# A change to a kernel

A Trainium2 kernel in raw Bass. Each change is traced through the code before it is run; then its result is given, and at the end why.

## The inputs

From the reference program:

~~~python
kernel_name = 'mk_adaln_ffn_d4_seqx_r8_fb1cd3'
~~~

The reference program's inputs, by name, type and shape:

~~~text
x: float32 [4, 256, 256]
fside_BxSxS_0: float32 [4, 256, 256]
cond_512: float32 [4, 64]
L0_cond_w: float32 [256]
L0_cond_u: float32 [256]
L0_ffn_w_gate: float32 [1024, 256]
L0_ffn_w_up: float32 [1024, 256]
L0_ffn_w_down: float32 [256, 1024]
L1_cond_w: float32 [256]
L1_cond_u: float32 [256]
L1_ffn_rw1: float32 [256, 128]
L1_ffn_rw2: float32 [128, 8]
L1_ffn_w1: float32 [8, 256, 1024]
L1_ffn_b1: float32 [8, 1024]
L1_ffn_w2: float32 [8, 1024, 256]
L1_ffn_b2: float32 [8, 256]
L2_cond_w: float32 [256]
L2_cond_u: float32 [256]
L2_ffn_wq_gate: int32 [704, 256]
L2_ffn_s_gate: float32 [704]
L2_ffn_wq_up: int32 [704, 256]
L2_ffn_s_up: float32 [704]
L2_ffn_wq_down: int32 [256, 704]
L2_ffn_s_down: float32 [256]
L3_cond_w: float32 [256]
L3_cond_u: float32 [256]
L3_ffn_ln_w: float32 [256]
L3_ffn_ln_b: float32 [256]
L3_ffn_W1: float32 [1024, 256]
L3_ffn_b1: float32 [1024]
L3_ffn_W2: float32 [256, 1024]
L3_ffn_b2: float32 [256]
~~~

## The kernel

This version passes the check below. Parts that the changes do not touch are left out, as marked.

~~~python
from contextlib import ExitStack
import concourse.bass as bass
from concourse import mybir
P = 128
ALU = mybir.AluOpType
ACT = mybir.ActivationFunctionType
F32 = mybir.dt.float32
F32R = mybir.dt.float32r
BF16 = mybir.dt.bfloat16
I32 = mybir.dt.int32
I16 = mybir.dt.int16
U32 = mybir.dt.uint32
AX = mybir.AxisListType
MAGIC = 1.5 * 2.0 ** 23
def bass_adaln_ffn_stack(nc: bass.Bass, A, out: bass.AP):
    B, S, C = A["x_bsc"].shape[0], 256, 256
    NT = B * S
    T = NT // P
    KC = C // P
# ... lines 20 to 27 left out
    H3 = 1024
    HC3 = H3 // P
    NB = C // 32
    RING = 3
    TILES = (2 * NT + E) // P + E
    with ExitStack() as ctx:
# ... lines 34 to 37 left out
        x = sb("x", [P, T, C])
# ... lines 39 to 46 left out
        y1 = sb("y1", [P, T, C])
# ... lines 48 to 53 left out
        big = sb("big", [P, 16384])
# ... lines 55 to 60 left out
        identb = sb("identb", [P, P], BF16)
        pick = sb("pick", [P, P], BF16)
        onesf = sb("onesf", [P, P])
        magic = sb("magic", [P, 2])
        w3T = sb("w3T", [P, 2, KC * H3], BF16)
        ps = [ctx.enter_context(nc.psum_tensor(f"bank{i}", [P, 512], F32)) for i in range(8)]
        wgu = big[:, 0:4096].rearrange("p (m k h) -> p m k h", m=2, k=KC)
        wd = big[:, 4096:6144].rearrange("p (c n) -> p c n", c=HC0)
        wgu_t = big[:, 6144:8192].bitcast(BF16).rearrange("p (m k h) -> p m k h", m=2, k=KC)
        wd_t = big[:, 8192:9216].bitcast(BF16).rearrange("p (c n) -> p c n", c=HC0)
        z = big[:, 9216:13312].rearrange("p (t h) -> p t h", t=4)
        q0T = big[:, 13312:14336].bitcast(BF16).rearrange("p (k t) -> p k t", k=KC)
        q2T = [big[:, w:w + 512].bitcast(BF16).rearrange("p (c t) -> p c t", c=HC0) for w in (14336, 14848)]
# ... lines 74 to 76 left out
        dc = [w3T[:, k].bitcast(F32) for k in range(2)]
        r0 = [big[:, 13312:14336], big[:, 14336:15360], yT[:, 0], yT[:, 0]]
        swept = [(df, db, nf, nb), (yT[:, 0], yT[:, 1], big[:, 11264:12288], big[:, 12288:13312])]
        swept += [swept[0], swept[0]]
        gv0 = [gv, big[:, 15360:16384], gv, gv]
        decay0 = [decay, big[:, 9216:9216 + NT + 1], decay, decay]
        silu0 = big[:, 15360:16384].rearrange("p (b n) -> p b n", b=2)
        W2_AT = KC * HI
        EW = W2_AT + IC * C
        hT = [yT[:, k].rearrange("p (c t) -> p c t", c=IC) for k in range(2)]
        W1_AT = RING * EW + NT
        b1r = big[0:E, W1_AT:W1_AT + HI]
        b1s = big[:, W1_AT + W2_AT:W1_AT + W2_AT + IC * TILES].rearrange("p (c j) -> p c j", c=IC)
        w1c = [w3T[:].rearrange("p m n -> p (m n)").bitcast(F32), big[:, W1_AT:W1_AT + W2_AT], y1[:].rearrange("p t c -> p (t c)")]
        gcT = big[0:2 * E, RING * EW:RING * EW + NT]
        yr = [y1[:], g[:, 0].rearrange("p k (a c) -> p (k a) c", c=C)]
# ... lines 93 to 96 left out
        brf = scr[:, 5120:6400]
        lnb = scr[:, 6400:6656]
        br = scr[:, 6656:7296].bitcast(BF16)
        G = T // 2
        h2T = [big[:, 1536 * j:1536 * (j + 1)].rearrange("p (c t) -> p c t", c=HC2) for j in range(2)]
        silu2 = [big[:, 13824 + 512 * j:14336 + 512 * j] for j in range(3)]
        y3 = [big[:, 3840 + 512 * j:4352 + 512 * j] for j in range(2)]
        res = big[:, 4864:5888].bitcast(BF16).rearrange("p (t c) -> p t c", t=T)
        xh = big[:, 5888:6400].rearrange("p (t c) -> p t c", t=2)
        hb = big[:, 6400:6656].bitcast(BF16).rearrange("p (t c) -> p t c", t=2)
        hq = [big[:, 6656 + 256 * j:6912 + 256 * j].bitcast(BF16).rearrange("p (t c) -> p t c", t=2) for j in range(2)]
        hqT = [big[:, 7168 + 256 * j:7424 + 256 * j].bitcast(BF16).rearrange("p (k t) -> p k t", k=KC) for j in range(2)]
        a3 = [big[:, 7680 + 512 * j:8192 + 512 * j].bitcast(BF16) for j in range(2)]
        gl3 = [big[:, 8704 + 512 * j:9216 + 512 * j].bitcast(BF16) for j in range(2)]
        m3 = big[:, 9728:10752]
# ... lines 112 to 117 stand in the diff
        w3q = v[:].rearrange("p k t -> p (k t)").bitcast(BF16).rearrange("p (m n) -> p m n", m=2)
        r3t = g[:, 1].rearrange("p k t -> p (k t)").rearrange("p (t c) -> p t c", t=T)
        ss = small[:, 0:8]
        amax = small[:, 8:16]
        r_ = small[:, 16:24]
        ax = small[:, 24:32]
        kq = small[:, 32:40]
        fx = small[:, 40:56].rearrange("p (m t) -> p m t", m=2)
        wsum = small[:, 56:59]
        wmean = small[:, 59:62]
        wscale = small[:, 62:65]
        rw1 = sb("rw1", [P, KC, P])
        rw2 = sb("rw2", [P, E])
        cb = sb("cb", [2 * E, C])
        xg = sb("xg", [P, 3, C])
        ygT = sb("ygT", [P, 2, KC, P])
        nident = ygT[:, 0, 0]
        yo = sb("yo", [P, 2, C])
        squares0 = [xg[:, j // 2].bitcast(BF16)[:, (j % 2) * C:(j % 2 + 1) * C] for j in range(6)] + \
                   [yo[:, 0].bitcast(BF16)[:, j * C:(j + 1) * C] for j in range(2)]
        zeros = sb("zeros", [P, C])
        tri = sb("tri", [P, P])
        Y1 = nc.dram_tensor("token_rows", (1 + NT, C), F32, kind="Internal").ap()
        YG = nc.dram_tensor("slot_outputs", (TILES * P, C), F32, kind="Internal").ap()
# ... lines 142 to 186 left out
        NAMES = """zeroed ld_sgu ld_v ld_small ld_w ld_w3 ld_cb y1_ready y1_tr cum_ready pos_ready
# ... lines 188 to 192 left out
            silu_ready z_ready sq2 amax2 rms2_in rms2_pow scale2 q2_magic q2_tr q2T_ready
            down_ready x_l0 sig1 yT_ready rh_ready rh_gelu logits lg_shift lg_exp masks_ready             gate_ready gcT_tr gcT_ready ps1_ready ps2_ready bias_ready l1_done             w3q w3t w3_copy l2_int xt2_tr sig2 y2_ready y2h_ready y2T_ready gu2_ready silu2_ready h2_ready down2 x_l2             r3_tr r3_copy sig3 y3_ready var3 pow3 hq3 hq3_tr hq3T u3_ready a3_ready g3_ready q3_ready
            q3_tr q3T_ready d3_ready ob_ready x_done stored w3_copy2 r3_copy2 bias_added br_ready b1_ready ld_b1 b1_turned b1s_ready w1_ready y1_stored a_ready b_ready rows_ps rows_ready ek_free zero_row""".split()
        s = {n: sem(n) for n in NAMES}
        ld_xg = [sem(f"ld_xg_{i}") for i in range(3)]
        yg_stored = [sem(f"yg_stored_{i}") for i in range(2)]
        ld_yr = [sem(f"ld_yr_{i}") for i in range(T)]
        block = ctx.enter_context(nc.Block())
        HP2 = HC2 // 2
        turns = ["x0"]
        for p in range(G):
            turns += [(p, c, m) for c in range(HP2) for m in range(2)]
            if p == 0:
                turns += ["x1", "x2"]
# ... lines 207 to 212 stand in the diff
            n = turns.index(turn) - 3
            if n < 0:
                return None
            last = turns[n]
            if isinstance(last, str):
                return "sig2", int(last[1]) + 1
            return ("h2_ready" if last[2] else "silu2_ready"), HP2 * last[0] + last[1] + 1
        def tile_cols(i):
            return slice(i * P, (i + 1) * P)
        def down_bank(i):
            return ps[4][:, 0:C] if i == T - 1 else ps[2][:, (i % 2) * C:(i % 2 + 1) * C]
        def add_down(dve, ve, i):
            dve.wait_ge(s["down_ready"], i + 1 if i >= T - 2 else 2 * (i // 2) + 2)
            ve.scalar_tensor_tensor(x[:, i], down_bank(i), fx[:, 1, i:i + 1], x[:, i],
                                    ALU.mult, ALU.add).then_inc(s["x_l0"], 1)
        def transpose_w3(pe, te):
            pe.wait_ge(s["w3q"], 2)
            for b in range(4):
                bank = ps[b][:].bitcast(BF16)
                for j in range(8):
                    if b < 2:
                        src = w3q[:, 0, j * C + b * P:j * C + (b + 1) * P]
                    else:
                        c, k = 4 * (b - 2) + j // 2, j % 2
                        src = w3q[:, 1, k * H3:(k + 1) * H3].rearrange("p (i r) -> p r i", r=HC3)[:, c]
                    ins = te.transpose(bank[:, j * P:(j + 1) * P], src, identb[:])
                ins.then_inc(s["w3t"], 1)
        @block.sync
        def _(sp):
            sp.dma_start(cond[:], A["cond"].unsqueeze(0).to_broadcast([P, B, A["cond"].shape[1]])).then_inc(s["ld_small"], 16)
# ... lines 243 to 258 left out
            for e in range(E):
# ... lines 260 to 264 left out
                at = (e % RING) * EW
                sp.dma_start(big[:, at:at + W2_AT].rearrange("p (k i) -> p k i", k=KC),
                             A["moe_w1"][e].rearrange("(k p) i -> p k i", p=P)).then_inc(s["ld_w"], 16)
                sp.dma_start(big[:, at + W2_AT:at + EW].rearrange("p (c n) -> p c n", c=IC),
# ... lines 269 to 271 left out
            for i in range(T):
                sp.wait_ge(s["x_done"], i + 1)
# ... lines 274 to 276 left out
        def _(pool):
            gp = nc.gpsimd
            steps = [0]
            def link(ins):
                steps[0] += 1
                ins.then_inc(s["pool_step"], 1)
                pool.wait_ge(s["pool_step"], steps[0])
# ... lines 284 to 313 left out
            gp.tensor_copy(identb[:], identf[:]).then_inc(s["consts"], 1)
# ... lines 315 to 334 left out
            link(gp.memset(pick[:], 0.0))
            for row in (0, 64, 96):
                link(gp.memset(pick[row:row + 1, :], 1.0))
            pool.wait_ge(s["ld_l3rows"], 16 * 5)
            link(gp.tensor_copy(br, brf))
            link(gp.tensor_tensor(brf[64:P], brf[64:P], br[64:P], ALU.subtract))
            link(gp.tensor_copy(br[64:P], brf[64:P]))
            link(gp.tensor_tensor(brf[96:P], brf[96:P], br[96:P], ALU.subtract))
            gp.tensor_copy(br[96:P], brf[96:P]).then_inc(s["br_ready"], 1)
# ... lines 344 to 356 left out
            for p in range(G):
                power(p, s["var3"], p + 1, r_[:, 2 * p:2 * p + 2], ss[:, 2 * p:2 * p + 2], s["pow3"])
        @block.scalar
        def _(act):
            sc = nc.scalar
            steps = [0]
            def link(ins):
                steps[0] += 1
                ins.then_inc(s["act_step"], 1)
                act.wait_ge(s["act_step"], steps[0])
# ... lines 367 to 377 left out
            def decay_of(n):
                if n >= 2:
                    act.wait_ge(s["swept"], 4 if n == 2 else 12)
                sc.activation(decay0[n], template, ACT.Copy, scale=ew[:, n // KC, n % KC:n % KC + 1]).then_inc(s["decay_ready"], 1)
# ... lines 382 to 388 left out
            def ternary(m):
                src = wgu[:, m] if m < 2 else wd
                dst = wgu_t[:, m] if m < 2 else wd_t
                link(sc.activation(src, src, ACT.Identity, bias=magic[:, 0:1], scale=wscale[:, m:m + 1]))
                sc.activation(dst, src, ACT.Sign, bias=magic[:, 1:2]).then_inc(s["w_ternary"], 1)
# ... lines 394 to 396 left out
            for b in range(B):
                ins = sc.activation(decay[:, b * S + 1:(b + 1) * S], tf[:, 2, b:b + 1].to_broadcast([P, S - 1]), ACT.Copy,
# ... lines 399 to 402 left out
            for b in range(B):
                ins = sc.activation(template[:, b * S + 1:(b + 1) * S], tf[:, 2, b:b + 1].to_broadcast([P, S - 1]), ACT.Copy)
# ... lines 405 to 415 left out
            link(sc.activation(y0t, x[:], ACT.Sigmoid))
            act.wait_ge(s["tf2_ready"], 2)
            for b in range(B):
                yb = y0t[:, 2 * b:2 * b + 2]
                sc.activation(yb, yb, ACT.Copy, scale=tf[:, 0, b:b + 1]).then_inc(s["sx_ready"], 1)
# ... lines 421 to 434 left out
            sc.preload_act_table(ACT.Silu)
            act.wait_ge(s["scale_ready"], 1)
            for i in range(T):
                sc.activation(y0t[:, i], y0t[:, i], ACT.Identity, bias=magic[:, 0:1],
                              scale=kq[:, i:i + 1]).then_inc(s["q_magic"], 1)
            decay_of(3)
            def silu(i):
                for h in range(2):
# ... lines 443 to 446 left out
                    sc.activation(silu0[:, n % 2], ps[6 - 2 * (n % 2)][:], ACT.Silu,
# ... lines 448 to 453 left out
            def offset(i):
                act.wait_ge(s["scale2"], i // 2 + 1)
                sc.activation(z[:, i % 4], z[:, i % 4], ACT.Identity, bias=magic[:, 0:1],
                              scale=kq[:, i:i + 1]).then_inc(s["q2_magic"], 1)
            def evict(i):
                for h in range(2):
# ... lines 460 to 462 left out
                    sc.activation(q2T[i % 2][:, 4 * h:4 * h + 4], ps[h][:].rearrange("p (c t) -> p c t", c=4),
                                  ACT.Identity, bias=magic[:, 1:2]).then_inc(s["q2T_ready"], 1)
# ... lines 465 to 485 left out
            sc.preload_act_table(ACT.Sigmoid)
            for i in range(T):
                act.wait_ge(s["x_l0"], i + 1)
                sc.activation(y1[:, i], x[:, i], ACT.Sigmoid).then_inc(s["sig1"], 1)
            for h in range(2):
                for k in range(KC):
                    act.wait_ge(s["y1_tr"], 2 * h + k + 1)
                    sc.activation(yT[:, k, h * 512:(h + 1) * 512], ps[4 + 2 * h + k][:], ACT.Copy).then_inc(s["yT_ready"], 1)
# ... lines 494 to 500 left out
            def copy_gcT(h):
                act.wait_ge(s["gcT_tr"], h + 1)
                sc.activation(gcT[:, h * 512:(h + 1) * 512], ps[6][0:2 * E, :], ACT.Copy).then_inc(s["gcT_ready"], 1)
            def copy_w1(j):
                at = act.value_load(table[0:1, j:j + 1], min_val=0, max_val=(RING - 1) * EW)
# ... lines 506 to 509 left out
                elif j == 2:
                    act.wait_ge(s["y1_stored"], 16 * (T // 2))
                sc.activation(w1c[j % 3], big[:, bass.ds(at, W2_AT)], ACT.Copy).then_inc(s["w1_ready"], 1)
# ... lines 513 to 515 left out
            sc.activation(b1s, ps[5][:, 0:IC * TILES].rearrange("p (c j) -> p c j", c=IC), ACT.Copy).then_inc(s["b1s_ready"], 1)
            def copy_xT(j):
# ... lines 518 to 520 left out
                sc.activation(ygT[:, j % 2].rearrange("p k t -> p (k t)"), ps[0][:, 0:C], ACT.Copy).then_inc(s["xt_copy"], 1)
            def gelu_tile(j):
                if j >= 2:
                    act.wait_ge(s["ps2_ready"], j - 1)
                for c in range(IC):
                    if c % 4 == 0:
                        act.wait_ge(s["ps1_ready"], 2 * j + c // 4 + 1)
                    ins = sc.activation(hT[j % 2][:, c], ps[1 + 2 * (j % 2) + c // 4][:, (c % 4) * P:(c % 4 + 1) * P], ACT.Gelu,
                                        bias=b1s[:, c, j:j + 1])
                    if c % 4 == 3:
                        ins.then_inc(s["h1_ready"], 1)
            def store_yo(j):
# ... lines 533 to 535 left out
                sc.activation(yo[:, j % 2], ps[5 + 2 * (j % 2)][:, 0:C], ACT.Copy).then_inc(s["yo_ready"], 1)
                act.wait_ge(s["yo_ready"], j + 1)
                act.dma_start(YG[j * P:(j + 1) * P, :], yo[:, j % 2]).then_inc(yg_stored[j % 2], 16)
            sc.preload_act_table(ACT.Gelu)
# ... lines 540 to 542 left out
            def load_w3():
                act.wait_ge(s["ek_free"], 1)
                act.dma_start(w3nat[0].rearrange("p (c k) -> p c k", c=HC3),
                              A["w3a"].rearrange("(p c) k -> p c k", c=HC3)).then_inc(s["ld_w3"], 16)
# ... lines 547 to 552 left out
            def load_rows():
                act.wait_ge(s["ratio_ready"], 4)
                for dst, n in ((sdrow, "s_down"), (lnw, "ln_w"), (lnb, "ln_b"), (brf[:, 0:H3], "b3a"), (brf[:, H3:H3 + C], "b3b")):
                    act.dma_start(dst, A[n].unsqueeze(0).to_broadcast([P, A[n].shape[0]])).then_inc(s["ld_l3rows"], 16)
            for j in range(TILES):
                if j == 15:
                    load_w3()
                elif j == 17:
                    load_rows()
                elif j == 18:
                    load_l2()
                gelu_tile(j)
                if j == TILES - 1:
                    sc.preload_act_table(ACT.Sigmoid)
# ... lines 567 to 575 left out
            for b in range(2, 4):
                act.wait_ge(s["w3t"], b + 1)
                sc.activation(w3T[:, 1, (b - 2) * 1024:(b - 1) * 1024], ps[b][:].bitcast(BF16), ACT.Copy).then_inc(s["w3_copy2"], 1)
            for b in range(2, 4):
                act.wait_ge(s["r3_tr"], b + 1)
                sc.activation(r3t[:, 2 * b:2 * b + 2].rearrange("p t c -> p (t c)"), ps[4 + b][:], ACT.Copy).then_inc(s["r3_copy2"], 1)
            def sigmoid_l2(p):
                act.wait_ge(s["xt2_tr"], p + 1)
                sc.activation(yT[:, :, 256 * p:256 * (p + 1)], bank_of(f"x{p}")[:].rearrange("p (k t) -> p k t", k=KC),
                              ACT.Sigmoid).then_inc(s["sig2"], 1)
            def head_y2(p):
# ... lines 587 to 589 left out
                sc.activation(y2r[:, p % 2, 0], yT[:, :, 256 * p:256 * (p + 1)], ACT.Copy).then_inc(s["y2h_ready"], 1)
            def sigmoid_l3(p):
                act.wait_ge(s["x_l2"], p + 1)
                if p >= 2:
                    act.wait_ge(s["y3_ready"], p - 1)
                sc.activation(y3[p % 2], x[:, 2 * p:2 * p + 2].rearrange("p t c -> p (t c)"), ACT.Sigmoid).then_inc(s["sig3"], 1)
            def silu_l2(p, c):
                n = HP2 * p + c
                act.wait_ge(s["gu2_ready"], 2 * n + 1)
                if n >= 3:
                    act.wait_ge(s["h2_ready"], n - 2)
                for j in range(2):
                    ins = sc.activation(silu2[n % 3][:, 256 * j:256 * j + 256], bank_of((p, c, 0))[:, 256 * j:256 * j + 256], ACT.Silu,
                                        scale=sgu[:, 0, 2 * c + j:2 * c + j + 1])
                ins.then_inc(s["silu2_ready"], 1)
            def copy_hqT(p):
# ... lines 606 to 617 stand in the diff
                sc.activation(gl3[i % 2], a3[i % 2], ACT.Gelu_apprx_tanh).then_inc(s["g3_ready"], 1)
            def copy_q3T(i):
                act.wait_ge(s["q3_tr"], i + 1)
                if i >= 2:
# ... lines 622 to 632 stand in the diff
            sc.preload_act_table(ACT.Silu)
            for p in range(G + 2):
                if 1 <= p <= G:
# ... lines 636 to 641 stand in the diff
                    silu_l2(p, 0)
                if p >= 2:
                    copy_q3T(2 * p - 4)
                if p < G:
                    silu_l2(p, 1)
                if p >= 2:
                    copy_ob(2 * p - 4)
                if p >= 1 and p + 1 < G:
                    head_y2(p + 1)
                if p < G:
                    silu_l2(p, 2)
                if p == 0:
# ... lines 654 to 665 stand in the diff
        def _(dve):
            ve = nc.vector
            steps = [0]
            def link(ins):
                steps[0] += 1
                ins.then_inc(s["dve_step"], 1)
                dve.wait_ge(s["dve_step"], steps[0])
            def clamp(n):
                l, k = n // KC, n % KC
                ve.tensor_scalar(g[:, l % 2, k], v[:, k], wu[:, 1, l, k:k + 1], 30.0, ALU.add, ALU.min).then_inc(s["clamped"], 1)
            dve.wait_ge(s["ld_small"], 32)
            link(ve.tensor_reduce(tf[:, 0], cond[:], AX.X, ALU.add))
            ve.tensor_scalar(tf[:, 0], tf[:, 0], -1.0, 80.0, ALU.mult, ALU.min).then_inc(s["tf_sum"], 1)
            dve.wait_ge(s["ld_v"], 16)
            ve.tensor_scalar(ek[:, 0], v[:, 0], 30.0, None, ALU.min).then_inc(s["ek_raw"], 1)
# ... lines 681 to 727 left out
            def y0_of(n):
                d = dc[n]
                dve.wait_ge(s["num_ps"], n + 1)
                for h in range(2):
                    c = slice(h * 512, (h + 1) * 512)
# ... lines 733 to 738 left out
            def rt1_of(n, b, src):
                c = slice((n % KC) * P, (n % KC + 1) * P)
                return ve.scalar_tensor_tensor(rt1[:, 2 * b:2 * b + 2, c], dc[n % 2][:, b * 256:(b + 1) * 256].rearrange("p (t c) -> p t c", t=2),
                                               tf[:, 0, b:b + 1], src.rearrange("p (t c) -> p t c", t=2), ALU.mult, ALU.mult)
            def late_ratio(n):
# ... lines 744 to 763 left out
                for b in range(B):
                    c = slice(b * S, (b + 1) * S)
# ... lines 766 to 775 left out
            link(ve.tensor_scalar(wmean, ps[7][:, 0:3], 1.0 / (C * H0), 1e-5, ALU.mult, ALU.max))
# ... lines 777 to 795 left out
            ve.tensor_scalar(ss, ss, 1.0 / C, 1e-6, ALU.mult, ALU.add).then_inc(s["stat_tok"], 1)
# ... lines 797 to 805 left out
            int8_scale(slice(0, T), 1)
# ... lines 807 to 842 left out
            for p in range(T // 2):
                a, b = 2 * p, 2 * p + 1
                c = slice(a, a + 2)
# ... lines 846 to 859 left out
                elif p == 2:
# ... lines 861 to 865 left out
                elif p <= 2:
# ... lines 867 to 873 left out
                elif p == 1:
# ... lines 875 to 882 left out
            for b in range(T // 2):
# ... lines 884 to 886 left out
                elif b == 2:
# ... lines 888 to 898 left out
            ve.tensor_tensor(lg, l_ps, rmax.unsqueeze(2).to_broadcast([P, T, E]), ALU.subtract).then_inc(s["lg_shift"], 1)
# ... lines 900 to 902 left out
            link(ve.tensor_tensor(pr, pr, rsum.unsqueeze(2).to_broadcast([P, T, E]), ALU.mult))
            io_e = iota_e.unsqueeze(1).to_broadcast([P, T, E])
            io_99 = iota99.unsqueeze(1).to_broadcast([P, T, E])
            for k in range(2):
                link(ve.tensor_reduce(top[:, k], pr, AX.X, ALU.max))
                link(ve.tensor_tensor(cand, pr, top[:, k].unsqueeze(2).to_broadcast([P, T, E]), ALU.is_equal))
                link(ve.scalar_tensor_tensor(cand, cand, -99.0, io_99, ALU.mult, ALU.add))
                link(ve.tensor_reduce(idx[:, k], cand, AX.X, ALU.min))
                link(ve.tensor_tensor(mask[:, :, k], io_e, idx[:, k].unsqueeze(2).to_broadcast([P, T, E]), ALU.is_equal))
# ... lines 912 to 925 left out
            link(ve.scalar_tensor_tensor(slot, offs, 1.0, tbase.unsqueeze(2).to_broadcast([P, E, T]), ALU.add, ALU.add))
# ... lines 927 to 934 left out
            link(ve.tensor_tensor(in_tile, iota_t[:].unsqueeze(1).to_broadcast([P, 2 * T, TILES]),
                                  slot_of[:, 0].unsqueeze(2).to_broadcast([P, 2 * T, TILES]), ALU.is_equal))
            ve.tensor_tensor(holds[:, :, 0], in_tile, iota_i[:].rearrange("p k t -> p (k t)").unsqueeze(2).to_broadcast([P, 2 * T, TILES]), ALU.mult)
            ve.tensor_scalar(holds[:, :, 1], in_tile, iota_p[:, 1:2], None, ALU.mult).then_inc(s["b_ready"], 1)
            for k in range(2):
                c = slice(k * T, (k + 1) * T)
                ve.tensor_tensor(in_slot[:, c], iota_r[:].unsqueeze(1).to_broadcast([P, T, P]),
                                 slot_of[:, 1, c].unsqueeze(2).to_broadcast([P, T, P]), ALU.is_equal).then_inc(s["a_ready"], 1)
            link(ve.tensor_tensor(tcmp[:], iota_t[:].unsqueeze(2).to_broadcast([P, TILES, E]),
                                  tend.unsqueeze(1).to_broadcast([P, TILES, E]), ALU.is_ge))
# ... lines 945 to 962 left out
            ve.tensor_tensor(gate, mask[:, :, 0], top[:, 0].unsqueeze(2).to_broadcast([P, T, E]), ALU.mult)
            link(ve.tensor_tensor(tmp64, mask[:, :, 1], top[:, 1].unsqueeze(2).to_broadcast([P, T, E]), ALU.mult))
# ... lines 965 to 967 left out
            for k in range(2):
                link(ve.tensor_tensor(nmask[:, :, k], nmask[:, :, k], act_e[:, k].unsqueeze(1).to_broadcast([P, T, E]), ALU.mult))
                link(ve.tensor_tensor(nmask[:, :, k], nmask[:, :, k], top[:, k].unsqueeze(2).to_broadcast([P, T, E]), ALU.mult))
# ... lines 971 to 980 left out
            for m in range(2):
                w3v = w3nat[m].rearrange("p (n j) -> p n j", j=32)
                half = ex_w[m][:, 1].unsqueeze(2).to_broadcast([P, 64, 32])
                link(ve.tensor_reduce(ex_w[m][:, 0], w3v, AX.X, ALU.max, apply_absolute_value=True))
                link(block_scales(64, ex_w[m]))
                link(ve.tensor_tensor(w3v, w3v, ex_w[m][:, 2].unsqueeze(2).to_broadcast([P, 64, 32]), ALU.min))
                link(ve.tensor_tensor(w3v, w3v, half, ALU.add))
                ve.tensor_tensor(w3q[:, m].rearrange("p (n j) -> p n j", j=32), w3v, half, ALU.subtract).then_inc(s["w3q"], 1)
# ... lines 989 to 996 left out
            ve.tensor_tensor(qd, qd, sdrow.unsqueeze(1).to_broadcast([P, HC2, C]), ALU.mult).then_inc(s["l2_int"], 1)
            for b in range(2):
                dve.wait_ge(s["w3t"], b + 1)
                ve.tensor_copy(w3T[:, 0, b * 1024:(b + 1) * 1024], ps[b][:].bitcast(BF16)).then_inc(s["w3_copy"], 1)
# ... lines 1001 to 1004 left out
            ve.tensor_copy(b1t.rearrange("p (r i) -> p r i", r=HC3),
                           br[:, 0:H3].rearrange("p (i r) -> p r i", r=HC3)).then_inc(s["b1_ready"], 1)
# ... lines 1007 to 1016 left out
            def scale_y2(p):
                dve.wait_ge(s["sig2"], p + 1)
                c = slice(256 * p, 256 * (p + 1))
                ve.tensor_tensor(yT[:, :, c], yT[:, :, c], ratio[:, 0, :, c], ALU.mult).then_inc(s["y2_ready"], 1)
            def rest_y2(p):
                dve.wait_ge(s["y2h_ready"], p + 1)
                c = slice(256 * p, 256 * (p + 1))
# ... lines 1024 to 1034 left out
            def add_l2(p):
                dve.wait_ge(s["down2"], p + 1)
                dve.wait_ge(s["l1_done"], 2 * p + 2)
                ve.tensor_tensor(pair(x, p), pair(x, p), ps[3][:], ALU.add).then_inc(s["x_l2"], 1)
            def norm_stats(p):
# ... lines 1040 to 1042 left out
                ve.tensor_tensor(pair(res, p), y3[p % 2], pair(r3t, p), ALU.mult).then_inc(s["y3_ready"], 1)
                dve.wait_ge(s["y3_ready"], p + 1)
                for i in (2 * p, 2 * p + 1):
                    ins = ve.bn_stats(st3[:, i], res[:, i])
# ... lines 1047 to 1051 left out
            def norm_apply(p):
                for t in range(2):
                    ins = ve.scalar_tensor_tensor(xh[:, t], res[:, 2 * p + t], mv3[:, 2 * p + t, 0:1], lnw, ALU.subtract, ALU.mult)
# ... lines 1055 to 1061 left out
            def norm_scales(p):
# ... lines 1063 to 1068 left out
                ve.tensor_scalar(hinverse.bitcast(I16), bits, -1.0 / 65536, 260.0 * 128, ALU.mult, ALU.add)
                link(ve.tensor_scalar(hunit.bitcast(I16), bits, 1.0 / 65536, -6.0 * 128, ALU.mult, ALU.add))
            def norm_quant(p):
                hb3 = hb.rearrange("p t (n j) -> p (t n) j", j=32)
                link(ve.tensor_tensor(hb3, hb3, hinverse.unsqueeze(2).to_broadcast([P, 16, 32]), ALU.mult))
                link(ve.tensor_scalar(hb.bitcast(I16), hb, 127.0, None, ALU.min))
                if p >= 2:
                    dve.wait_ge(s["hq3_tr"], p - 1)
                ve.tensor_tensor(hq[p % 2].rearrange("p t (n j) -> p (t n) j", j=32), hb3.bitcast(I16),
                                 hunit.unsqueeze(2).to_broadcast([P, 16, 32]), ALU.mult).then_inc(s["hq3"], 1)
                dve.wait_ge(s["hq3"], p + 1)
            unit = ex3[:, 1:3].rearrange("p m n -> p (m n)").bitcast(BF16)[:, 0:P]
            inverse = ex3[:, 1:3].rearrange("p m n -> p (m n)").bitcast(BF16)[:, P:2 * P]
            by_block = [P, 32, 4]
            def gelu_scales(i):
                dve.wait_ge(s["g3_ready"], i + 1)
                top3 = ex3[:, 0, 0:32]
                link(ve.tensor_reduce(top3, gl3[i % 2].rearrange("p (r n q) -> p n r q", r=HC3, q=4), AX.XY, ALU.max, apply_absolute_value=True))
                link(ve.tensor_scalar(top3.bitcast(I32), top3.bitcast(I32), 0x7F800000, None, ALU.bitwise_and))
                link(ve.tensor_scalar(top3, top3, 2.0 ** -120, None, ALU.max))
                bits = top3.bitcast(I32).unsqueeze(2).to_broadcast(by_block)
                ve.tensor_scalar(inverse.bitcast(I16).rearrange("p (n q) -> p n q", q=4), bits, -1.0 / 65536, 260.0 * 128, ALU.mult, ALU.add)
                link(ve.tensor_scalar(unit.bitcast(I16).rearrange("p (n q) -> p n q", q=4), bits, 1.0 / 65536, -6.0 * 128, ALU.mult, ALU.add))
            def gelu_quant(i):
                t = m3[:, 0:512].bitcast(BF16)
                t3 = t.rearrange("p (r i) -> p r i", r=HC3)
                g3 = gl3[i % 2].rearrange("p (r i) -> p r i", r=HC3)
                link(ve.tensor_tensor(t3, g3, inverse.unsqueeze(1).to_broadcast([P, HC3, P]), ALU.mult))
                link(ve.tensor_scalar(t.bitcast(I16), t, 127.0, None, ALU.min))
                if i >= 2:
                    dve.wait_ge(s["q3_tr"], i - 1)
# ... lines 1100 to 1108 stand in the diff
            combine(0)
            scale_y2(0)
            rest_y2(0)
# ... lines 1112 to 1119 stand in the diff
                    gate_l2(p, 0)
                if p == 0:
                    combine(1)
                if 1 <= p <= G:
                    norm_apply(p - 1)
                if p < G:
                    gate_l2(p, 1)
                if 1 <= p <= G:
                    norm_scales(p - 1)
                if p < G:
                    gate_l2(p, 2)
                if p >= 1 and p + 1 < G:
# ... lines 1132 to 1142 stand in the diff
                    rest_y2(1)
                if p + 2 < G:
                    combine(p + 2)
                if 1 <= p <= G:
                    gelu_scales(2 * p - 2)
                if p < G:
                    add_l2(p)
                if 1 <= p <= G:
                    gelu_quant(2 * p - 2)
            for i in range(T - 3, T):
                finish_tile(i)
        @block.tensor
        def _(pe):
            te = nc.tensor
            def add_up(bank, n, part, of_den, tiles):
# ... lines 1158 to 1162 left out
                elif part == 1:
# ... lines 1164 to 1166 left out
                src, unit = ((minus, nident), (plus, identf[:]), (fwd, identf[:]), (bwd, identf[:]))[part]
                for i in tiles:
                    at = i - tiles[0]
                    ins = te.matmul(ps[bank + at // 4][:, (at % 4) * P:(at % 4 + 1) * P], src[:, tile_cols(i)], unit,
                                    start=(part == 0 and at % 4 == 0), stop=(part == 3 and at % 4 == 3))
# ... lines 1172 to 1180 left out
            te.matmul(ps[7][:, 0:3], onesf[:], wsum, start=True, stop=True).then_inc(s["wabs_sum"], 1)
# ... lines 1182 to 1189 left out
            def gate_up(i, h):
# ... lines 1191 to 1194 left out
                for m in range(2):
                    for k in range(KC):
                        ins = te.matmul(ps[6 + m - 2 * (n % 2)][:], q0T[:, k, tile_cols(i)],
                                        wgu_t[:, m, k, h * 512:(h + 1) * 512], start=(k == 0), stop=(k == KC - 1))
                ins.then_inc(s["gu_ready"], 1)
            def turn_y0(q):
                for i in (2 * q, 2 * q + 1):
                    pe.wait_ge(s["q_magic"], i + 1)
                    for k in range(KC):
                        ins = te.transpose(ps[4 + (q + 2) % 4][:, k * 256 + (i % 2) * P:k * 256 + (i % 2 + 1) * P],
                                           y0t[:, i, k * P:(k + 1) * P], identf[:])
                ins.then_inc(s["q_tr"], 1)
            def turn(i):
                pe.wait_ge(s["q2_magic"], i + 1)
                for h in range(2):
                    if i >= 1:
                        pe.wait_ge(s["q2T_ready"], 2 * i - 1 + h)
                    for c in range(4):
                        ins = te.transpose(ps[h][:, c * P:(c + 1) * P], z[:, i % 4, (4 * h + c) * P:(4 * h + c + 1) * P], identf[:])
                    ins.then_inc(s["q2_tr"], 1)
            def down(i):
# ... lines 1216 to 1218 left out
                for c in range(HC0):
                    ins = te.matmul(down_bank(i), q2T[i % 2][:, c], wd_t[:, c], start=(c == 0), stop=(c == HC0 - 1))
                ins.then_inc(s["down_ready"], 1)
            def keep_clock(bank, n):
                for _ in range(n):
                    te.matmul(ps[bank][:], identb[:], zeros[:].bitcast(BF16), start=True, stop=True)
# ... lines 1225 to 1237 left out
            for p in range(1, T // 2):
# ... lines 1239 to 1245 left out
                elif p == 2:
# ... lines 1247 to 1270 left out
            def ratio_to_tokens(l, bank, dst_sem):
                for i in range(T):
                    for k in range(KC):
                        ins = te.transpose(ps[bank + i // 2][:, (i % 2) * C + k * P:(i % 2) * C + (k + 1) * P],
# ... lines 1275 to 1278 left out
            for h in range(2):
                pe.wait_ge(s["y1_ready"], 2 * h + 2)
                for k in range(KC):
                    for i in range(4):
                        ins = te.transpose(ps[4 + 2 * h + k][:, i * P:(i + 1) * P], y1[:, 4 * h + i, k * P:(k + 1) * P], identf[:])
                    ins.then_inc(s["y1_tr"], 1)
            for h in range(2):
                pe.wait_ge(s["yT_ready"], 2 * h + 2)
                for k in range(KC):
                    ins = te.matmul(ps[h][:], rw1[:, k], yT[:, k, h * 512:(h + 1) * 512], start=(k == 0), stop=(k == KC - 1))
                ins.then_inc(s["rh_ready"], 1)
            for i in range(T):
                pe.wait_ge(s["rh_gelu"], i // 4 + 1)
                ins = te.matmul(ps[2][:, i * E:(i + 1) * E], hrT[:, tile_cols(i)], rw2[:], start=True, stop=True)
            ins.then_inc(s["logits"], 1)
            pe.wait_ge(s["masks_ready"], 1)
            te.matmul(ps[3][:, 0:T * E], tri[:], msum, start=True, stop=True)
            te.matmul(ps[3][:, T * E:2 * T * E], onesf[:], msum, start=True, stop=True)
            te.matmul(ps[7][:, 0:2 * T * E], onesf[:], small[:, 320:448], start=True, stop=True).then_inc(s["cum_ready"], 1)
            pe.wait_ge(s["b_ready"], 1)
            for n in range(2 * T):
                pe.wait_ge(s["a_ready"], n // T + 1)
                ins = te.matmul(ps[6][:, 0:2 * TILES], in_slot[:, n], holds[:, n].rearrange("p m j -> p (m j)"),
                                start=(n == 0), stop=(n == 2 * T - 1))
            ins.then_inc(s["rows_ps"], 1)
            def turn_gates(h):
# ... lines 1305 to 1309 left out
                for i in range(4):
                    ins = te.transpose(ps[6][0:2 * E, i * P:(i + 1) * P], gc[:, 4 * h + i].rearrange("p m e -> p (m e)"), identf[:])
                ins.then_inc(s["gcT_tr"], 1)
            def x_transpose(j):
# ... lines 1314 to 1316 left out
                for k in range(KC):
                    ins = te.transpose(ps[0][:, k * P:(k + 1) * P], xg[:, j % 3, k * P:(k + 1) * P], identf[:])
                ins.then_inc(s["xt_ready"], 1)
            def down_tile(j, at):
# ... lines 1321 to 1323 left out
                for c in range(IC):
                    ins = te.matmul(ps[5 + 2 * (j % 2)][:, 0:C], hT[j % 2][:, c], big[:, bass.ds(at + (W2_AT + c * C), C)],
# ... lines 1326 to 1329 left out
            for c in range(IC):
                ins = te.matmul(ps[5][:, c * TILES:(c + 1) * TILES], b1r[:, c * P:(c + 1) * P], of_tile[0:E, :], start=True, stop=True)
            ins.then_inc(s["b1_turned"], 1)
            keep_clock(3, 3)
            x_transpose(0)
            keep_clock(3, 2)
            before = None
            for j in range(TILES):
                at = pe.value_load(table[0:1, j:j + 1], min_val=0, max_val=(RING - 1) * EW)
# ... lines 1339 to 1342 left out
                for c in range(IC):
                    for k in range(KC):
                        ins = te.matmul(ps[1 + 2 * (j % 2) + c // 4][:, (c % 4) * P:(c % 4 + 1) * P],
# ... lines 1346 to 1354 left out
                before = at
            down_tile(TILES - 1, before)
            transpose_w3(pe, te)
# ... lines 1358 to 1364 left out
            keep_clock(6, 8)
# ... lines 1366 to 1368 left out
            def bias(p):
                for i in (2 * p, 2 * p + 1):
                    ins = te.matmul(ps[bias_banks[p]][:, (i % 2) * C:(i % 2 + 1) * C], gcT[:, tile_cols(i)], cb[:], start=True, stop=True)
                ins.then_inc(s["bias_ready"], 1)
            def x_to_channels(p):
# ... lines 1374 to 1377 left out
                for k in range(KC):
                    for t in range(2):
                        ins = te.transpose(bank_of(f"x{p}")[:, k * 256 + t * P:k * 256 + (t + 1) * P],
                                           x[:, 2 * p + t, k * P:(k + 1) * P], identf[:])
                ins.then_inc(s["xt2_tr"], 1)
            def gate_up_l2(p, c, m):
                if freed((p, c, m)):
                    of, count = freed((p, c, m))
                    pe.wait_ge(s[of], count)
                for part in range(2):
                    if c == 0 and m == 0:
                        pe.wait_ge(s["y2T_ready" if part else "y2h_ready"], p + 1)
                    for j in range(2):
                        for k in range(KC):
                            ins = te.matmul(bank_of((p, c, m))[:, j * 256:(j + 1) * 256], qgu[:, m, k, (2 * c + j) * P:(2 * c + j + 1) * P],
                                            y2r[:, p % 2, part, k], start=(part == 0 and j == 0 and k == 0),
                                            stop=(part == 1 and j == 1 and k == KC - 1))
                ins.then_inc(s["gu2_ready"], 1)
            def down_l2(p, t):
                pe.wait_ge(s["h2_ready"], HP2 * (p + 1))
                if p >= 1:
                    pe.wait_ge(s["x_l2"], p)
                for c in range(HC2):
                    ins = te.matmul(ps[3][:, t * C:(t + 1) * C], h2T[p % 2][:, c, t * P:(t + 1) * P], qd[:, c],
# ... lines 1402 to 1404 left out
            def norm_to_channels(p):
                pe.wait_ge(s["hq3"], p + 1)
                if p >= 1:
                    pe.wait_ge(s["q3T_ready"], 2 * p - 1)
                for k in range(KC):
                    for t in range(2):
                        ins = te.transpose(ps[6][:].bitcast(BF16)[:, k * 256 + t * P:k * 256 + (t + 1) * P],
                                           hq[p % 2][:, t, k * P:(k + 1) * P], identb[:])
                ins.then_inc(s["hq3_tr"], 1)
            def up_l3(i):
                pe.wait_ge(s["hq3T"], i // 2 + 1)
                for h in range(2):
                    if i >= 1:
                        pe.wait_ge(s["a3_ready"], 2 * i - 1 + h)
                    elif h == 0:
                        pe.wait_ge(s["b1_ready"], 1)
                    for k in range(KC):
                        te.matmul(ps[4 + h][:], hqT[i // 2 % 2][:, k, (i % 2) * P:(i % 2 + 1) * P],
                                  w3T[:, 0, k * H3 + h * 512:k * H3 + (h + 1) * 512], start=(k == 0), stop=False)
                    te.matmul(ps[4 + h][:], pick[:], b1t[:, h * 512:(h + 1) * 512], start=False, stop=True).then_inc(s["u3_ready"], 1)
            def turn_l3(i):
                pe.wait_ge(s["q3_ready"], i + 1)
                if i == 0 or i % 2 and i + 1 < T:
                    pe.wait_ge(s["hq3T"], (i + 3) // 2)
                else:
                    pe.wait_ge(s["q3T_ready"], i)
                for c in range(HC3):
                    ins = te.transpose(ps[6][:].bitcast(BF16)[:, c * P:(c + 1) * P], q3[i % 2][:, c * P:(c + 1) * P], identb[:])
                ins.then_inc(s["q3_tr"], 1)
            def down_l3(i):
                pe.wait_ge(s["q3T_ready"], i + 1)
                if i >= 1:
                    pe.wait_ge(s["ob_ready"], i)
                else:
                    pe.wait_ge(s["bias_added"], G)
# ... lines 1440 to 1453 stand in the diff
                if p < G:
                    gate_up_l2(p, 0, 0)
                    gate_up_l2(p, 0, 1)
                if p >= 2:
# ... lines 1458 to 1467 stand in the diff
                    x_to_channels(1)
                if p < G:
                    down_l2(p, 0)
                if p == G:
                    keep_clock(0, 16)
                if 1 <= p <= G:
                    norm_to_channels(p - 1)
# ... lines 1475 to 1485 stand in the diff
    import concourse.bacc as bacc
    from concourse.bass_utils import run_bass_kernel_spmd as run
    a = {k: np.asarray(w) for k, w in inputs.items()}
    B, S, C = a["x"].shape
    def cols(w):
        return np.moveaxis(w.reshape(*w.shape[:-1], -1, 128), -1, 0)
    def pad_last(w, n):
        return np.concatenate([w, np.zeros((*w.shape[:-1], n - w.shape[-1]), w.dtype)], -1)
    hq = -(-a["L2_ffn_s_gate"].shape[0] // 128) * 128
    arrays = {
        "x_bsc": a["x"],
        "xT": a["x"].reshape(B * S, C).T,
        "kT": a["fside_BxSxS_0"].reshape(B * S, C).T,
        "cond": a["cond_512"],
        "wu_cols": cols(np.stack([np.stack([a[f"L{l}_cond_{n}"] for l in range(4)]) for n in "wu"])),
# ... lines 1501 to 1523 left out
    A = {n[3:]: nc.dram_tensor(n, w.shape, mybir.dt.from_np(w.dtype), kind="ExternalInput").ap()
         for n, w in arrays.items()}
    out = nc.dram_tensor("out_x", (B, S, C), F32, kind="ExternalOutput").ap()
# ... lines 1527 to 1529 left out
~~~

## The check

Each version is built for the chip and then run in the instruction-level simulator with its race detector on. The run must end, and the outputs must be finite and agree with the reference within bounds. A version can fail by a data race, a semaphore race, a deadlock, NaN or inf, wrong values, a read of memory that it has not written, or a refusal by the build. The simulator fills memory that was never written with NaN and refuses most reads of bytes that still belong to an earlier tile.

## Change 1, to the kernel above

~~~diff
--- before.py
+++ after.py
@@ -112,6 +112,7 @@
         q3 = [big[:, 10752 + 512 * j:11264 + 512 * j].bitcast(BF16) for j in range(2)]
         q3T = [big[:, 11776 + 512 * j:12288 + 512 * j].bitcast(BF16).rearrange("p (c t) -> p c t", c=HC3) for j in range(2)]
         ob = [big[:, 12800 + 128 * j:12928 + 128 * j].bitcast(BF16) for j in range(2)]
+        ob_pair = big[:, 12800:13056].bitcast(BF16)
         ob2 = big[:, 13056:13184].bitcast(BF16)
         b1t = big[:, 13312:13824].bitcast(BF16)
         w3nat = [ek[:].rearrange("p k t -> p (k t)"), ekv[:].rearrange("p k t -> p (k t)")]
@@ -207,6 +208,7 @@
             elif p + 2 < G:
                 turns += [f"x{p + 2}"]
         bias_banks = (3, 4, 5, 7)
+        last_bank = (ps[6], ps[3])
         def bank_of(turn):
             return ps[turns.index(turn) % 3]
         def freed(turn):
@@ -606,12 +608,13 @@
                 act.wait_ge(s["hq3_tr"], p + 1)
                 sc.activation(hqT[p % 2], ps[6][:].bitcast(BF16)[:, 0:512].rearrange("p (k t) -> p k t", k=KC),
                               ACT.Copy).then_inc(s["hq3T"], 1)
+            def copy_u3(i):
+                for h in range(2):
+                    act.wait_ge(s["u3_ready"], 2 * i + h + 1)
+                    if i >= 2:
+                        act.wait_ge(s["g3_ready"], i - 1)
+                    sc.activation(a3[i % 2][:, h * 512:(h + 1) * 512], ps[4 + h][:], ACT.Copy).then_inc(s["a3_ready"], 1)
             def gelu_l3(i):
-                for h in range(2):
-                    n = 2 * i + h
-                    act.wait_ge(s["u3_ready"], n + 1)
-                    ins = sc.activation(a3[i % 2][:, h * 512:(h + 1) * 512], ps[4 + h][:], ACT.Copy)
-                    ins.then_inc(s["a3_ready"], 1)
                 act.wait_ge(s["a3_ready"], 2 * i + 2)
                 if i >= 2:
                     act.wait_ge(s["q3_ready"], i - 1)
@@ -622,11 +625,16 @@
                     act.wait_ge(s["d3_ready"], i - 1)
                 sc.activation(q3T[i % 2], ps[6][:].bitcast(BF16).rearrange("p (c t) -> p c t", c=HC3),
                               ACT.Copy).then_inc(s["q3T_ready"], 1)
+            def copy_last(h):
+                act.wait_ge(s["q3_tr"], T + h)
+                act.wait_ge(s["d3_ready"], T - 2)
+                sc.activation(q3T[(T - 1) % 2][:, 4 * h:4 * h + 4], last_bank[h][:].bitcast(BF16)[:, 0:4 * P].rearrange("p (c t) -> p c t", c=4),
+                              ACT.Copy).then_inc(s["q3T_ready"], 1)
             def copy_ob(i):
                 act.wait_ge(s["d3_ready"], i + 1)
                 if i >= 2:
                     act.wait_ge(s["x_done"], i - 1)
-                sc.activation(ob[i % 2], ps[7][:, 0:C], ACT.Copy).then_inc(s["ob_ready"], 1)
+                sc.activation(ob[(i + 1) % 2], ps[7][:, 0:C], ACT.Copy).then_inc(s["ob_ready"], 1)
             act.wait_ge(s["ld_sgu"], 16)
             sigmoid_l2(0)
             head_y2(0)
@@ -636,6 +644,8 @@
                     sigmoid_l3(p - 1)
                 if p >= 1 and p + 1 < G:
                     sigmoid_l2(p + 1)
+                if 1 <= p < G:
+                    sc.preload_act_table(ACT.Silu)
                 if p >= 3:
                     copy_ob(2 * p - 5)
                 if p < G:
@@ -654,12 +664,23 @@
                     sigmoid_l2(1)
                     head_y2(1)
                 if 1 <= p <= G:
+                    sc.preload_act_table(ACT.Gelu_apprx_tanh)
+                if 2 <= p <= G:
+                    gelu_l3(2 * p - 3)
+                if 1 <= p <= G:
                     copy_hqT(p - 1)
-                    sc.preload_act_table(ACT.Gelu_apprx_tanh)
+                    copy_u3(2 * p - 2)
                     gelu_l3(2 * p - 2)
-                if p >= 2:
+                if 1 <= p < G:
+                    sc.preload_act_table(ACT.Sigmoid)
+                if p == G + 1:
+                    copy_last(0)
+                    copy_last(1)
+                elif p >= 2:
                     copy_q3T(2 * p - 3)
                 if 1 <= p <= G:
+                    copy_u3(2 * p - 1)
+                if p == G:
                     gelu_l3(2 * p - 1)
             copy_ob(T - 1)
         @block.vector
@@ -1100,9 +1121,27 @@
                 ve.tensor_tensor(q3[i % 2].rearrange("p (r i) -> p r i", r=HC3), t3.bitcast(I16),
                                  unit.unsqueeze(1).to_broadcast([P, HC3, P]), ALU.mult).then_inc(s["q3_ready"], 1)
                 dve.wait_ge(s["q3_ready"], i + 1)
+            def last_quant(h):
+                half = slice(4 * h, 4 * h + 4)
+                i = T - 1
+                t = m3[:, 0:512].bitcast(BF16)[:, 512 * h:512 * h + 512]
+                t3 = t.rearrange("p (r i) -> p r i", r=4)
+                link(ve.tensor_tensor(t3, gl3[i % 2].rearrange("p (r i) -> p r i", r=HC3)[:, half],
+                                      inverse.unsqueeze(1).to_broadcast([P, 4, P]), ALU.mult))
+                link(ve.tensor_scalar(t.bitcast(I16), t, 127.0, None, ALU.min))
+                dve.wait_ge(s["q3_tr"], i - 1)
+                ve.tensor_tensor(q3[i % 2].rearrange("p (r i) -> p r i", r=HC3)[:, half], t3.bitcast(I16),
+                                 unit.unsqueeze(1).to_broadcast([P, 4, P]), ALU.mult).then_inc(s["q3_ready"], 1)
+            def finish_pair(i):
+                dve.wait_ge(s["ob_ready"], i + 2)
+                at = slice(i, i + 2)
+                link(ve.tensor_tensor(ob_pair, ob_pair, res[:, at].rearrange("p t c -> p (t c)"), ALU.add))
+                ve.tensor_tensor(x[:, at].rearrange("p t c -> p (t c)"), x[:, at].rearrange("p t c -> p (t c)"), ob_pair,
+                                 ALU.add).then_inc(s["x_done"], 2)
+                dve.wait_ge(s["x_done"], i + 2)
             def finish_tile(i):
                 dve.wait_ge(s["ob_ready"], i + 1)
-                link(ve.tensor_tensor(ob2, ob[i % 2], res[:, i], ALU.add))
+                link(ve.tensor_tensor(ob2, ob[(i + 1) % 2], res[:, i], ALU.add))
                 ve.tensor_tensor(x[:, i], x[:, i], ob2, ALU.add).then_inc(s["x_done"], 1)
                 dve.wait_ge(s["x_done"], i + 1)
             dve.wait_ge(s["ld_sgu"], 16)
@@ -1112,8 +1151,6 @@
             for p in range(G + 2):
                 if 1 <= p <= G:
                     norm_stats(p - 1)
-                if 3 <= p <= G:
-                    finish_tile(2 * p - 5)
                 if p >= 1 and p + 1 < G:
                     scale_y2(p + 1)
                 if p < G:
@@ -1132,11 +1169,16 @@
                     rest_y2(p + 1)
                 if 1 <= p <= G:
                     norm_quant(p - 1)
-                if 2 <= p <= G:
-                    finish_tile(2 * p - 4)
+                if 3 <= p <= G:
+                    finish_pair(2 * p - 5)
+                elif p == 2:
+                    finish_tile(0)
                 if p >= 2:
                     gelu_scales(2 * p - 3)
-                if p >= 2:
+                if p == G + 1:
+                    last_quant(0)
+                    last_quant(1)
+                elif p >= 2:
                     gelu_quant(2 * p - 3)
                 if p == 0:
                     scale_y2(1)
@@ -1440,14 +1482,28 @@
                 for c in range(HC3):
                     te.matmul(ps[7][:, 0:C], q3T[i % 2][:, c], w3T[:, 1, c * C:(c + 1) * C], start=(c == 0), stop=False)
                 te.matmul(ps[7][:, 0:C], pick[:], br[:, H3:H3 + C], start=False, stop=True).then_inc(s["d3_ready"], 1)
-            bias(0)
-            bias(1)
-            keep_clock(6, 5)
+            def turn_last(h):
+                pe.wait_ge(s["q3_ready"], T + h)
+                pe.wait_ge(s["q3T_ready"], T - 1)
+                if h:
+                    pe.wait_ge(s["x_l2"], G)
+                for c in range(4):
+                    ins = te.transpose(last_bank[h][:].bitcast(BF16)[:, c * P:(c + 1) * P],
+                                       q3[(T - 1) % 2][:, (4 * h + c) * P:(4 * h + c + 1) * P], identb[:])
+                ins.then_inc(s["q3_tr"], 1)
+            def down_last():
+                pe.wait_ge(s["ob_ready"], T - 1)
+                for c in range(HC3):
+                    if c % 4 == 0:
+                        pe.wait_ge(s["q3T_ready"], T + c // 4)
+                    te.matmul(ps[7][:, 0:C], q3T[(T - 1) % 2][:, c], w3T[:, 1, c * C:(c + 1) * C], start=(c == 0), stop=False)
+                te.matmul(ps[7][:, 0:C], pick[:], br[:, H3:H3 + C], start=False, stop=True).then_inc(s["d3_ready"], 1)
+            for p in range(G):
+                bias(p)
+            keep_clock(6, 12)
             x_to_channels(0)
-            bias(2)
-            bias(3)
             pe.wait_ge(s["l2_int"], 1)
-            keep_clock(6, 4)
+            keep_clock(6, 9)
             for p in range(G + 2):
                 if p >= 1 and p + 1 < G:
                     x_to_channels(p + 1)
@@ -1458,10 +1514,12 @@
                     turn_l3(2 * p - 4)
                 if p < G:
                     gate_up_l2(p, 1, 0)
+                    gate_up_l2(p, 1, 1)
+                if p >= G:
+                    keep_clock(0, 3)
                 if p >= 2:
                     down_l3(2 * p - 4)
                 if p < G:
-                    gate_up_l2(p, 1, 1)
                     gate_up_l2(p, 2, 0)
                     gate_up_l2(p, 2, 1)
                 if p == 0:
@@ -1475,11 +1533,16 @@
                     up_l3(2 * p - 2)
                 if p < G:
                     down_l2(p, 1)
-                if p >= 2:
+                if p == G + 1:
+                    keep_clock(0, 8)
+                    turn_last(0)
+                    turn_last(1)
+                    down_last()
+                elif p >= 2:
                     turn_l3(2 * p - 3)
                 if 1 <= p <= G:
                     up_l3(2 * p - 1)
-                if p >= 2:
+                if 2 <= p <= G:
                     down_l3(2 * p - 3)
 def kernel(**inputs):
     import numpy as np
~~~

### Trace

Step 1. The hunks, in order.
- `ob_pair` views big 12800:13056, the bytes of `ob[0]` and `ob[1]`.
- `last_bank = (ps[6], ps[3])`.
- `copy_u3(i)` is split out of `gelu_l3`; it touches a3, ps[4], ps[5], u3_ready, g3_ready and a3_ready.
- `copy_last(h)` reads ps[6] or ps[3] and writes half of q3T[1]. `copy_ob` now writes `ob[(i + 1) % 2]`.
- The scalar loop gets table preloads, and `gelu_l3(2p-3)` moves one trip later.
- Vector gains `last_quant` and `finish_pair` (x_done +2). The `finish_tile(2p-5)` block is removed.
- Tensor gains `turn_last` and `down_last`. All bias calls come first, keep_clock counts grow, and `gate_up_l2(p, 1, 1)` moves before `down_l3(2p-4)`.

Step 2. Sizes. S=256 and finish_tile covers T=8 tiles, so G=4. With `gate_up_l2` c = 0, 1, 2, HP2=3. `ob_pair` is 256 words, or 512 bf16. `res[:, at]` and `x[:, at]` are each 512 elements. `ob2` starts at 13056, so it does not overlap `ob_pair`.

Step 3. Do the ob slots match the pairing? Tile 0 goes to ob[1], 1 to ob[0], 2 to ob[1], 3 to ob[0], 4 to ob[1], 5 to ob[0], 6 to ob[1], 7 to ob[0]. The pairs are (1,2) at p=3 and (3,4) at p=4, each in the order ob[0], ob[1], which matches `res[:, at]`. finish_tile reads `ob[(i + 1) % 2]`.

Step 4. x_done runs 1 (tile 0, p=2), 3, 5, 6, 7, 8. copy_ob(i) waits for x_done >= i-1. copy_ob(2) needs 1, and tile 0 has freed ob[1]. copy_ob(3) needs 2, met only at 3, after the whole pair. copy_ob(4) needs 3, copy_ob(5) needs 4 (met at 5), copy_ob(6) needs 5, copy_ob(7) needs 6. No reader is overtaken. The sync loop's wait i+1 ends at 8. The Trainium skill's overview speaks of compute semaphores incremented by 1, and here `then_inc(s["x_done"], 2)` adds 2. Only one engine increments it and every wait is `>=`, so the values are unambiguous. Whether the builder takes a 2 is not shown, which is a small residual risk.

Step 5. Can finish_pair stop the vector queue? At p=3 it waits for ob_ready 3. copy_ob(2) follows silu_l2(3,1) on scalar and needs d3_ready 3. Tensor's down_l3(2) at p=3 needs q3T_ready 3 and ob_ready 2. turn_l3(2) needs q3_ready 3, incremented by vector's gelu_quant(2) at the end of p=2. copy_ob(1) is scalar's early work at p=3 and needs down_l3(1), the tail of tensor p=2. Vector has already issued gate_l2(3,0..2) and norm_quant(2). No cycle. At p=4 it waits for ob_ready 5, with the same shape. x tile 4 was read by sigmoid_l3(2) before copy_ob(4) on the scalar queue.

Step 6. The a3 and gl3 rotation. Scalar order at p=1: copy_hqT(0), copy_u3(0), gelu(0), copy_u3(1). At p=2: gelu(1), copy_hqT(1), copy_u3(2), gelu(2), copy_q3T(1), copy_u3(3). At p=4: gelu(5), copy_u3(6), gelu(6), copy_q3T(5), copy_u3(7), gelu(7). copy_u3(2) overwrites a3[0] after g3_ready 1; copy_u3(3) overwrites a3[1] after g3_ready 2, from gelu(1). gelu(i) waits for a3_ready 2i+2 and q3_ready i-1. gelu(3) at p=3 needs q3_ready 2, from vector p=2. gelu(7) needs 6, from gelu_quant(5) at p=4, which comes before gelu_scales(6). The g3 increments remain in index order.

Step 7. Does the late gelu(1) starve vector? Vector p=2 waits for g3_ready 2 after norm_quant(1) and finish_tile(0). Scalar reaches gelu(1) after silu_l2(2,2), which needs only gate_up. Tensor's up_l3(2) needs a3_ready 3 and 4, set by copy_u3(1) at p=1. turn_l3(1) needs q3_ready 2 and hq3T 2. copy_hqT(1) needs norm_to_channels(1), which needs hq3 2 and q3T_ready 1. All are available, so this one runs through.

Step 8. The moved gate_up_l2(p,1,1). The turns are x0=0, (0,..)=1..6, x1=7, x2=8, (1,..)=9..14, x3=15, (2,..)=16..21, (3,..)=22..27. (2,1,1) is 19; its bank's previous turn is 16, so it waits for silu2_ready 7, from silu_l2(2,0), which scalar issues before copy_q3T(0). (3,1,1) is 25 and waits for silu2_ready 10; before silu_l2(3,0) scalar has only copy_ob(1), fed by p=2. The turn order is unchanged, and scalar issues each of these silus before anything that needs `down_l3(2p-4)`, so no circular wait arises.

Step 9. keep_clock on ps[0] at p=4 and p=5. The last ps[0] turn is 27, (3,2,1), read by the last gate. Tensor's down_l2(3,0) waited for `h2_ready` 12 before reaching p=4. The reader is finished, and there is no bank conflict. The operands identb and zeros are old constants.

Step 10. The tail on ps[6] and ps[3]. last_quant waits for q3_tr 6, so turn_l3(5) has read q3[1]. It increments q3_ready to 8 and then 9, and turn_last waits for exactly T+h = 8, 9. turn_last waits for q3T_ready 7, so copy_q3T(6) has drained ps[6]. For ps[3], `x_l2 >= G` means add_l2(3) has finished reading. q3_tr becomes 8 and 9, and copy_last waits for those plus d3_ready 6, so down_l3(5) has released q3T[1]. down_last waits for ob_ready 7 and for q3T_ready 8 and 9. The halves h=0 and h=1 use disjoint parts of m3, q3 and q3T. Inside last_quant, `link` orders each read after write.

Step 11. Tail liveness. Scalar p=5: copy_ob(5) (d3_ready 6 from tensor p=4, x_done 5), copy_q3T(6), copy_ob(6) (down_l3(6) waits for ob_ready 6, just set; x_done 5), copy_last(0), copy_last(1), copy_ob(7). Vector p=5: gelu_scales(7) with g3_ready 8, both last_quant calls, then finish_tile(5), (6), (7). copy_ob(7) needs x_done 6 from finish_tile(5). Everything drains.

Step 12. Operands. transpose output is bf16 into bf16 views, four 128-column blocks contiguous from the bank start, so even aligned pairs. copy_last reads 4*P bf16 from PSUM into SBUF. The quant ops are half-width forms of gelu_quant, with `unit` and `inverse` written by gelu_scales(7).

Step 13. The bias move. bias(2) writes ps[5] and bias(3) writes ps[7], now before x_to_channels(0). Their earlier contents are r3 transposes: `ps[4 + b]` is read for b=2, 3 under r3_copy2, so ps[7] has a scalar reader. The waits that precede, lines 1358 to 1364 and 1366 to 1368, are left out, as are 1374 to 1377 inside x_to_channels. If the guard for ps[5] or ps[7] sat only in x_to_channels, a race would result; the printed lines do not show one. combine(2) and combine(3) still wait downstream, down_l3(0) waits for `bias_added` G, and up_l3(0) writes ps[4], ps[5] only after hq3T, past combine(2).

Step 14. Tables. The preloads are hints around Silu, Gelu_apprx_tanh and Sigmoid. Each gelu follows its preload, and sigmoid_l3 and sigmoid_l2 follow the Sigmoid one. The Trainium skill says a back-end pass places a load before each activation that needs one.

Step 15. Weighing. No printed line yields a fault. The riskiest new access is turn_last(1) into ps[3], closed by `pe.wait_ge(s["x_l2"], G)`. The remaining doubts are the hidden guards of ps[5] and ps[7] under the early bias calls, and the increment of 2. The forecast is a pass.

Verdict before the run: it passes the check (chance of passing: 82 in 100).

### Result

The version passed the check. It also gave the right result on a Trainium2 chip.

## Why change 1 passed

A near version failed with a data race:

~~~text
PsumBankConflict: PSUM bank conflict (core 0): Activation READ(bank6) and the earlier PE WRITE(bank6) both use PSUM bank 6, partitions 0-31, and nothing orders them: the earlier instruction is PE instruction #1719 and engine Activation is only synchronized with PE instructions through #1715.
Prior Instruction I-6516 :  PE Matmult out=[dt.bfloat16@bank6_set+896:[[1024, 128], [1, 128]]] in=[dt.bfloat16@identb_set:[[128, 128], [1, 128]], dt.bfloat16@big_set+23424:[[32768, 128], [1, 128]]] start_tensor_calc=True stop_tensor_calc=True is_transpose=True tile_size=(128, 128) tile_position=(0, 0)  update:S[q3_tr]++1
[cut]
~~~

From that version to this one:

~~~diff
--- before.py
+++ after.py
@@ -209,4 +209,5 @@
                 turns += [f"x{p + 2}"]
         bias_banks = (3, 4, 5, 7)
+        last_bank = (ps[6], ps[3])
         def bank_of(turn):
             return ps[turns.index(turn) % 3]
@@ -628,6 +629,5 @@
                 act.wait_ge(s["q3_tr"], T + h)
                 act.wait_ge(s["d3_ready"], T - 2)
-                c = slice(4 * h, 4 * h + 4)
-                sc.activation(q3T[(T - 1) % 2][:, c], ps[6][:].bitcast(BF16).rearrange("p (c t) -> p c t", c=HC3)[:, c],
+                sc.activation(q3T[(T - 1) % 2][:, 4 * h:4 * h + 4], last_bank[h][:].bitcast(BF16)[:, 0:4 * P].rearrange("p (c t) -> p c t", c=4),
                               ACT.Copy).then_inc(s["q3T_ready"], 1)
             def copy_ob(i):
@@ -1486,6 +1486,9 @@
                 pe.wait_ge(s["q3_ready"], T + h)
                 pe.wait_ge(s["q3T_ready"], T - 1)
-                for c in range(4 * h, 4 * h + 4):
-                    ins = te.transpose(ps[6][:].bitcast(BF16)[:, c * P:(c + 1) * P], q3[(T - 1) % 2][:, c * P:(c + 1) * P], identb[:])
+                if h:
+                    pe.wait_ge(s["x_l2"], G)
+                for c in range(4):
+                    ins = te.transpose(last_bank[h][:].bitcast(BF16)[:, c * P:(c + 1) * P],
+                                       q3[(T - 1) % 2][:, (4 * h + c) * P:(4 * h + c + 1) * P], identb[:])
                 ins.then_inc(s["q3_tr"], 1)
             def down_last():
~~~

The easiest place to break is the split last tile. `turn_last(0)` and `turn_last(1)` run back to back on the tensor queue, while `copy_last(0)` on scalar waits, of those transposes, only for `q3_tr` at `T`, the increment of the first half. Nothing makes the second half's transposes wait for that copy. What keeps it right is `last_bank = (ps[6], ps[3])`: the unordered pair then touches different banks.

In the near version both halves used `ps[6]`. The message names an Activation READ(bank6) against a PE WRITE(bank6) at `bank6_set+896`, a transpose that increments `q3_tr`, on partitions 0-31. Offset 896 is block 7 of 128, the last block of half 1. The reader is not printed, but its wait identifies `copy_last(0)`: it is synchronized with PE only through #1715, and the four transposes of half 1 are #1716 to #1719, so #1715 is the last transpose of the first half, whereas `copy_last(1)` waits for the increment of #1719 itself. The columns were disjoint, so only the bank rule, stated in the message and the PSUM skill page, condemns it.

The new bank's last reader is covered too: after `pe.wait_ge(s["x_l2"], G)`, `add_l2(3)` has read `ps[3]`. For `ps[6]`, `pe.wait_ge(s["q3T_ready"], T - 1)` waits for `copy_q3T(6)`.

The trace in hindsight. The forecast was right. Step 10 decided it: it closed the earlier readers of both banks. It did not say that `copy_last(0)` and `turn_last(1)` are unordered and safe only because the banks differ; step 1 merely lists `last_bank`. Step 8 names the right waits: turns 16 and 22 are `(2,0,0)` and `(3,0,0)`, whose m is 0, so they are silu2_ready 7 and 10. It is false at "scalar has only copy_ob(1)": `sigmoid_l3(2)` also stands before `silu_l2(3,0)` and waits for x_l2 3 and y3_ready 1, which harms nothing, since `add_l2(2)` comes in vector's p=2. Step 7 is false at "which needs only gate_up": `silu_l2(2,2)` has n = 8 and also waits for h2_ready 6. Step 14 is false at "sigmoid_l3 and sigmoid_l2 follow the Sigmoid one": in the loop the first Sigmoid preload comes at the end of p=1, after `sigmoid_l2(1)`, `sigmoid_l3(0)` and `sigmoid_l2(2)`. The pass does not depend on it. Step 13 rested on left-out lines; the pass settles its bias-guard doubt in the simulator, and the `then_inc` of 2 in step 4, which also gave right results on the chip.

To carry over. When a PSUM evacuation is split so that the copy of one half may overlap the tensor writes of the next, check that the halves lie in different banks, and that the newly used bank's last reader is waited for.
